# A change to a kernel

A Trainium2 kernel in raw Bass. Each change is traced through the code before it is run; then its result is given, and at the end why.

## The inputs

From the reference program:

~~~python
kernel_name = 'mk_gnn_preln_d4_gnn_r16_ca5f5a'
~~~

The reference program's inputs, by name, type and shape:

~~~text
x: float32 [6250, 128]
src: int32 [206250]
dst: int32 [206250]
edge_attr_10: float32 [206250, 10]
edge_weight: float32 [206250]
L0_gnn_weight: float32 [128, 128]
L0_gnn_bias: float32 [128]
L0_gnn_gamma: float32 [128]
L0_gnn_beta: float32 [128]
L1_gnn_Wq: float32 [128, 128]
L1_gnn_bq: float32 [128]
L1_gnn_Wk: float32 [128, 128]
L1_gnn_bk: float32 [128]
L1_gnn_Wv: float32 [128, 128]
L1_gnn_bv: float32 [128]
L1_gnn_We: float32 [128, 10]
L1_gnn_Wskip: float32 [128, 128]
L1_gnn_bskip: float32 [128]
L1_gnn_gamma: float32 [128]
L1_gnn_beta: float32 [128]
L2_gnn_W: float32 [128, 128]
L2_gnn_b: float32 [128]
L3_gnn_W: float32 [128, 128]
L3_gnn_W_self: float32 [128, 128]
~~~

## The kernel

This version passes the check below. Parts that the changes do not touch are left out, as marked.

~~~python
from contextlib import ExitStack
import concourse.bass as bass
from concourse import mybir
f32, bf16, i32, i16 = mybir.dt.float32, mybir.dt.bfloat16, mybir.dt.int32, mybir.dt.int16
ALU = mybir.AluOpType
ACT = mybir.ActivationFunctionType
AX = mybir.AxisListType
ENG = mybir.EngineType
P = 128
CH = 16
GR = 4
AR = 8
TABLES = 8
MASKED = 1.0e30
NOTHING = 1.0e29
LN_EPS = BN_EPS = 1e-5
def gnn_kernel(nc, x, src, dst, ea, ew, w0, b0, g0, be0, wq, bq, wk, bk, wv, bv, we, wskip, bskip,
               g1, be1, w2, b2, w3, wself, out):
    N, F = x.shape
    E = src.shape[0]
    ED = ea.shape[1]
    assert F == P
    W = (N + P - 1) // P
    NP = W * P
    T = (E + P - 1) // P
    assert T % GR == 0
    GN = T // GR + W - 1
    PB = (GN * GR + P - 1) // P
    PC = PB * P
    GQ = PC // GR
    NCH = PC // CH
    assert NCH % 2 == 0
    X1 = 1 + ED
    FX = F + X1
    XP = 3 * X1
    XX = 3 * XP
    SCALE = float(F) ** -0.5
    FAR = 1 << 13
    assert FAR >= NP + P
    FULL = N // P
    REST = N - FULL * P
    BLK = [(b, min(4, W - b)) for b in range(0, W, 4)]
    NB = len(BLK)
    QB = [(b, min(3, W - b)) for b in range(0, W, 3)]
    NQ = len(QB)
    assert N % 2 == 0
    FW = N // 2
    FP = T + FW - 1
    NBK = (FP + 63) // 64
    FB = NBK // 2
    assert FB * P == FP and FP == NBK * 64
    FA = (FW + P - 1) // P
    J = 2 * W
    HB = 16
    NPL = NBK // 4
    NPRE = NBK - NPL
    PRE_CH = NPRE * 4
    PRE_N = PRE_CH * 4
    ALL_CH = NBK * 4
    ALL_N = ALL_CH * 4
    AK = W + 2
    def dram(name, shape, dt):
        return nc.dram_tensor(name, shape, dt).ap()
    W1 = W + 1
    ROWS = P * W1
    def by_partition(t):
        return t.rearrange("(p w) f -> p w f", p=P)
# ... lines 68 to 85 left out
    with ctx:
        def sb(name, shape, dt=f32):
            return ctx.enter_context(nc.sbuf_tensor(name, shape, dt))
        def sem(name):
            return ctx.enter_context(nc.semaphore(name))
        X = sb("X", [P, W, F])
        NH = max(W * F, CH * FX + CH * P + GR * P + AR * FX)
        NR1 = max((3 * W * FX + 1) // 2, 5 * CH * P, 4 * PC, FB * 2 * P, (3 * W * P + 1) // 2, 2 * TABLES * 4 * P)
        hflat = sb("H", [P, NH])[:, :]
        H = hflat[:, 0:W * F].rearrange("p (w f) -> p w f", f=F)
        HT = sb("HT", [P, max(NP, 2 * P * ED + PC, 2 * PC, 3 * CH * P)])[:, :]
        accflat = sb("ACC", [P, max(W * FX, 2 * PC + FW + 1, 4 * PC, 3 * FP // 2)])[:, :]
        ACC = accflat[:, 0:W * FX].rearrange("p (w f) -> p w f", f=FX)
        r1 = sb("R1", [P, NR1])[:, :]
        R2 = sb("R2", [P, 2 * CH * P], f32)
        G = sb("G", [P, CH, FX])
# ... lines 102 to 127 left out
        WT = sb("WT", [P, 3, P])
        C = sb("C", [P, FX])
        VX = sb("VX", [P, X1])
        VXT = sb("VXT", [X1, P])
        xbias = sb("xbias", [X1, 1])
        r2b = R2[:, :].bitcast(bf16)
        def pairs(ap):
            return ap.rearrange("p (b e) -> p b e", e=P)
# ... lines 136 to 141 left out
        at = 2 * P * ED
# ... lines 143 to 159 left out
        W1F = FW + 1
        in_window, before_window = (hflat[:, k * W1F:(k + 1) * W1F] for k in range(2))
        starts = accflat[:, 2 * PC:2 * PC + W1F]
        number, count, total, start, order = (R2[:, P + k:P + k + 1] for k in range(5))
        at = P + 5
# ... lines 165 to 175 left out
        at = 0
# ... lines 177 to 183 left out
        at = (at + FA * FB + 1) // 2
# ... lines 185 to 196 left out
        assert at + NBK <= 2 * CH * P
        fine_rows = r1[:, 0:FB * 2 * P].rearrange("p (b k e) -> p b k e", k=2, e=P)
        fine_dst, fine_src = fine_rows[:, :, 0, :], fine_rows[:, :, 1, :]
        fine_sw = HT[:, 0:FB * P].rearrange("p (b e) -> p b e", e=P)
        cb, r1b, htb = accflat.bitcast(bf16), r1.bitcast(bf16), HT.bitcast(bf16)
        val_c, sl_c = cb[:, 0:FP], cb[:, FP:2 * FP]
        under = r1b[:, 0:2 * FP].rearrange("p (k q) -> p k q", k=2)
# ... lines 204 to 216 left out
        h_rem = accflat[:, 0:W * F].rearrange("p (w f) -> p w f", f=F)
        QT = accflat[:, 0:NP]
        QK = QT.rearrange("p (w n) -> p w n", n=P)
        QX3 = r1b[0:X1, 0:3 * NP].rearrange("p (i m) -> p i m", i=3)
        q_rem = l2[0:X1, 0:2 * 4 * P].rearrange("p (u m) -> p u m", u=2)
        at = 0
        GT = r1[:, at:at + 2 * GR * P].rearrange("p (u j e) -> p u j e", u=2, j=GR)
        at += 2 * GR * P
        GX = r1[0:XX, at:at + AR * GR * P // 2].bitcast(bf16).rearrange("p (u m) -> p u m", u=AR)
        at += AR * GR * P // 2
        masked = r1[:, at:at + 3 * GR * P].rearrange("p (k m) -> p k m", k=3)
        BEHIND = at + 3 * GR * P
        assert BEHIND <= NR1
        penalty = r2b[:, 2 * CH * P:4 * CH * P].rearrange("p (u j e) -> p u j e", u=2, j=CH)
        G_att = [G[:, :, :], hflat[:, 0:CH * FX].rearrange("p (j f) -> p j f", f=FX)]
        at = CH * FX
        locrow = hflat[:, at:at + CH * P].bitcast(bf16).rearrange("p (u m) -> p u m", u=2)
        at += CH * P
        ET = hflat[:, at:at + GR * P].rearrange("p (j n) -> p j n", n=P)
        at += GR * P
        sums = hflat[:, at:at + AR * FX].rearrange("p (j f) -> p j f", f=FX)
        assert at + AR * FX <= NH
        queries = R2[:, 0:AR * P].rearrange("p (j n) -> p j n", n=P)
        extras = [l2[0:XX, j * P // 2:(j + 1) * P // 2].bitcast(bf16) for j in range(AR)]
        winrow = R2[:, 0:PC // 2].bitcast(i16)
        EXT = r1[0:X1, 0:NP]
        FG = (FB + 3) // 4
        ew_rows = l2[:, 0:2 * 4 * P].rearrange("p (u j e) -> p u j e", u=2, j=4)
        w_parts = cols_pc[:, PC:PC + 3 * 2 * P].bitcast(bf16).rearrange("p (k m) -> p k m", k=3)
        at = FP + (NBK * W + 1) // 2
        w_rem = accflat[:, at:at + 4 * P]
        assert at + 4 * P <= accflat.shape[1] and PC + 6 * P <= cols_pc.shape[1]
        BW_load = [o[:, 0:NP] for o in (accflat, r1)]
        assert FP // 2 + J * HB // 2 <= cols_pc.shape[1] and 5 * J * HB <= 4 * CH * P
        hot_s2 = G[:, :, :].rearrange("p j f -> p (j f)")[:, 0:P * HB].bitcast(bf16).rearrange("p (u g j q) -> p u g j q", u=2, g=HB // 2, j=P)
        ramp2 = G[:, :, :].rearrange("p j f -> p (j f)")[:, P * HB:P * HB + P].bitcast(bf16).rearrange("p (j q) -> p j q", q=2)
        pieces = [r2b[:, k * J * HB:(k + 1) * J * HB] for k in range(5)] + [cols_pc.bitcast(bf16)[:, FP:FP + J * HB]]
        hot_w = [[o.rearrange("p (g j q) -> p g j q", g=HB // 2, j=J) for o in pieces[3 * u:3 * u + 3]] for u in range(2)]
        hot_v2 = l2[:, 0:J * HB // 2].bitcast(bf16).rearrange("p (g j q) -> p g j q", g=HB // 2, j=J)
        h_node = l2[:, J * HB // 2:J * HB // 2 + 2 * P].rearrange("p (u f) -> p u f", u=2)
        columns2 = cols_pc[:, 0:320].bitcast(bf16).rearrange("p (u k q) -> p u k q", u=2, k=5)
        at = 0
        pieces_a = []
        for _ in range(7):
            pieces_a.append(accflat[:, at:at + J * HB // 2].bitcast(bf16).rearrange("p (g j q) -> p g j q", g=HB // 2, j=J))
            at += J * HB // 2
        hot_wa, hot_va = [pieces_a[0:3], pieces_a[3:6]], pieces_a[6]
        ramp_a = accflat[:, at:at + P].bitcast(bf16).rearrange("p (j q) -> p j q", q=2)
        at += P
        columns_a = accflat[:, at:at + 320].bitcast(bf16).rearrange("p (u k q) -> p u k q", u=2, k=5)
        at += 320
        assert at <= accflat.shape[1]
        staged = [HT[0:J, k * HB * P:(k + 1) * HB * P] for k in range(3)]
        staged2 = [hflat[0:J, k * HB * P:(k + 1) * HB * P] for k in range(3)]
        assert 3 * HB * P <= NP
        at = BEHIND
        hot_sa = r1[:, at:at + P * HB].bitcast(bf16).rearrange("p (u g j q) -> p u g j q", u=2, g=HB // 2, j=P)
        at += P * HB
        assert at <= NR1 and NP == W * F
        H3T = r1[:, 0:NP]
        AGT = hflat[:, 0:NP]
        unordered = sb("unordered", [P, 1], i32)
        psum = ctx.enter_context(nc.psum_tensor("psum", [P, 8, 512], f32))
        def bank4(b):
            return psum[:, b, :].rearrange("p (k f) -> p k f", f=P)
        def dep(s):
            return psum[:, s // 3, (s % 3) * FX:(s % 3 + 1) * FX]
        words_p = psum[:, 4, 0:320].rearrange("p (u k) -> p u k", u=2)
        columns_p = psum[:, 4, 0:320].bitcast(bf16).rearrange("p (u k q) -> p u k q", u=2, k=5)
        words_a = columns_a.rearrange("p u k q -> p u (k q)").bitcast(i32)
        s_w = sem("weights_loaded")
        s_wt = sem("weights_transposed")
        s_wtc = sem("transposed_weights_copied")
        s_x = sem("x_loaded")
        s_iota = sem("iota_written")
        s_const = sem("constants_written")
        s_padd = sem("dst_table_filled")
# ... lines 294 to 354 left out
        s_use = sem("rows_used")
# ... lines 356 to 385 left out
        s_c = sem("correction_ready")
        s_et = sem("exponentials_transposed")
        s_etc = sem("exponentials_copied")
        s_acc = sem("attention_added")
# ... lines 390 to 394 left out
        s_we = sem("weighted_adjacency_copied")
# ... lines 396 to 402 left out
        TAIL = T * P - E
        assert 0 < TAIL and 0 < REST
        def fills(t, fill, m, end):
            for r0, r1_, c0 in [(T - 1, T, (P - TAIL) * m)] + [(r, min(r + P, end), 0) for r in range(T, end, P)]:
                for c in range(c0, P * m, P):
                    n = min(P, P * m - c)
                    yield t[r0:r1_, c:c + n], fill[0:r1_ - r0, 0:n]
# ... lines 410 to 412 left out
        WEIGHTS = 16 * (7 + 1 + 9 + 3)
        DST_PADS, PADS, ATTR_PADS = 16 * (1 + len(dst_fills)), 16 * (2 + len(src_ew_fills)), 16 * (1 + len(attr_fills))
        def load_windows(eng, first, n):
            return nc.values_load_multi_w_load_instructions(
                win[0:1, bass.ds(first, n)], engines=[eng], min_val=0, max_val=W - 1,
                skip_runtime_bounds_check_because="a count of at most W - 1 boundaries")[1]
        def load_flag(eng):
            return nc.values_load_multi_w_load_instructions(
                unordered[0:1, 0:1], engines=[eng], min_val=0, max_val=P,
                skip_runtime_bounds_check_because="a count of partitions")[1][0]
        assert PC % CH == 0 and GN >= 2 * AR
        def slot(p):
            return G_att[p // CH % 2][:, p % CH, :]
        def load_places(first, n):
            return nc.values_load_multi_w_load_instructions(
                put[0:1, bass.ds(first, n)], engines=[ENG.SP], min_val=0, max_val=W + AR - 1,
                skip_runtime_bounds_check_because="a window's number, or one of the places after them")[1]
        COLS_READY = 16 * (2 + FG)
        STEPS = GN + 5
        assert 2 * STEPS - 5 >= PRE_N
        LATE = NPL * 16
        SENDS = NB * (NPRE - 2)
        def builds_until(n):
            return PRE_N + min(LATE, (LATE * n + SENDS - 1) // SENDS)
        def builds_after(n):
            return range(builds_until(n), builds_until(n + 1))
        def one_hots_at(q):
            return 4 * (q - PRE_CH) * SENDS // LATE - 9
        def one_hots_before(n):
            return [(q, k) for q in range(PRE_CH, ALL_CH) for k in range(5) if one_hots_at(q) + 2 * k == n]
        @block.sync
        def _(sp):
# ... lines 445 to 504 left out
            def load_rows(c):
                if c >= 2:
                    sp.wait_ge(s_mem, c - 1)
                rows = loc_p[c * CH:(c + 1) * CH, :].rearrange("(a j) e -> a (j e)", a=1)
                sp.dma_start(locrow[:, c % 2, :], rows.broadcast_to([P, CH * P])).then_inc(s_lr[c % 2], 16)
            def load_attrs(m):
                if m >= 4:
                    sp.wait_ge(s_use, 2 * m - 6)
                h = m % 2 * CH // 2
                sp.dma_start(G_att[m // 2 % 2][:, h:h + CH // 2, F + 1:FX],
                             ea_p[m * CH // 2:(m + 1) * CH // 2, :].rearrange("j (e a) -> e j a", a=ED)).then_inc(s_ea[m % 4], 16)
            def load_queries(k):
                if k >= AR:
                    sp.wait_ge(s_row, k - AR + 1)
                number = numbers[k % GR]
                sp.dma_start(queries[:, k % AR, :], q_d[:, bass.ds(number, 1), :].rearrange("p a c -> p (a c)")).then_inc(s_qw[k % AR], 16)
                extra = x_d.rearrange("i a (w n) -> (i a) w n", n=P)[:, bass.ds(number, 1), :].broadcast_to([XP, 3, P])
                sp.dma_start(extras[k % AR], extra).then_inc(s_qw[k % AR], 16)
                parts = ea_x[k].rearrange("r j e -> r (j e)").unsqueeze(0).broadcast_to([3, XP, GR * P])
                sp.dma_start(GX[:, k % AR, :], parts).then_inc(s_qw[k % AR], 16)
            def put_sums(k):
                sp.wait_ge(s_acc, k + 1)
                sp.dma_start(sums_d.rearrange("(w n) f -> n w f", n=P)[:, bass.ds(places[k % GR], 1), :].rearrange("n a f -> n (a f)"),
                             sums[:, k % AR, :]).then_inc(s_fl[k % AR], 16)
# ... lines 529 to 541 left out
            def load_columns(i):
                o = columns_a if i < NPRE else columns2
                if i not in (0, 1, NPRE, NPRE + 1):
                    sp.wait_ge(s_wo, 4 * i - 4)
                sp.dma_start(o[:, i % 2], cols_d[:, :, 64 * i:64 * i + 64]).then_inc(s_pc[i % 2], 16)
            def store_pairs(c):
                sp.wait_ge(s_we, 4 * c + 4)
                o = (staged if c < PRE_CH else staged2)[c % 3]
                sp.dma_start(bw_d[c // 4][HB * (c % 4):HB * (c % 4 + 1)].rearrange("q m c -> m q c"),
                             o.rearrange("m (q c) -> m q c", c=P)).then_inc(s_bst[c % 3], 16)
# ... lines 552 to 554 left out
            AHEAD = 8
# ... lines 556 to 573 left out
            for k in range(AR):
                sp.wait_ge(s_fl[k], 16 * len(range(k, GN, AR)))
            sp.wait_ge(s_wb, PRE_N)
            for k in range(3):
                sp.wait_ge(s_bst[k], 16 * len(range(k, PRE_CH, 3)))
            for c in range(4):
                w0_, w1_ = 4 * (NB * c // 4), min(W, 4 * (NB * (c + 1) // 4))
                sp.dma_start(ACC[:, w0_:w1_, :], sums_d[w0_ * P:w1_ * P, :].rearrange("(w n) f -> n w f", n=P)).then_inc(s_ea[c], 16)
            sp.wait_ge(s_acc, GN)
            sp.dma_start(HT[:, 0:NP], turned_d).then_inc(s_x, 16)
            for i in (NPRE, NPRE + 1):
                load_columns(i)
            def load_block(i):
                if i >= 2:
                    sp.wait_ge(s_tm, NB * (i - 1))
                if i >= NPRE:
                    for k in range(3):
                        sp.wait_ge(s_bst[k], 16 * len(range(k, 4 * i + 4, 3)))
                sp.dma_start(BW_load[i % 2], bw_d[i].rearrange("q (d w) c -> (q d) (w c)", d=2)).then_inc(s_al[i % 2], 16)
# ... lines 593 to 622 left out
        def _(pool):
            pool.iota(iota_i[:, :], [[1, P]], base=0, channel_multiplier=0).then_inc(s_iota, 1)
            pool.iota(iota_p[:, :], [[0, 1]], base=0, channel_multiplier=1).then_inc(s_iota, 1)
            pool.memset(hflat[:, 0:2 * W1F], 0.0).then_inc(s_iota, 1)
            pool.wait_ge(s_place, 1)
            with pool.If(load_flag(ENG.Pool) > 0):
# ... lines 629 to 671 left out
            def gather_attrs(k):
                if k == 0:
                    pool.wait_ge(s_pade, ATTR_PADS)
                    pool.wait_ge(s_hsplit, 1)
                if k >= 2:
                    pool.wait_ge(s_eaw[k % 2], 16 * (k // 2))
                    pool.wait_ge(s_arl, 2 * k - 3)
                tile = bass.IndirectOffsetOnAxis(ap=toff[:, k:k + 1], axis=0)
                pool.indirect_dma_start(out=rows_ea[:, k % 2, :], out_offset=None, in_=ea_t, in_offset=tile).then_inc(s_eag[k % 2], 16)
            def gather_weights(r):
                g = r // 4
                if g >= 2:
                    pool.wait_ge(s_ft, 2 * FG + g - 1)
                tile = bass.IndirectOffsetOnAxis(ap=toff_f[:, r:r + 1], axis=0)
                pool.indirect_dma_start(out=ew_rows[:, g % 2, r % 4, :], out_offset=None, in_=ew_t, in_offset=tile).then_inc(s_hx[g % 2], 16)
            def add_nodes(l):
                for b in range(NBK):
                    first = pool.value_load(node0[0:1, b:b + 1], min_val=0, max_val=2 * FW - 2)
                    pool.wait_ge(s_me, l * NBK + b + 1)
                    if l * NBK + b > 0:
                        pool.wait_ge(s_pd, 16 * (l * NBK + b))
                    pool.dma_start(agg_d[l][bass.ds(first, P), :], node_s[:, b % 2, :], accum_op=ALU.add).then_inc(s_pd, 16)
                    if l == 0 and b % 4 == 3 and b // 4 < PB:
                        gather_attrs(b // 4)
                    if l == 0 and b < FB:
                        gather_weights(b)
# ... lines 698 to 702 left out
            for p in range(GN * GR):
                if p % GR == 0 and p >= 2 * CH:
                    pool.wait_ge(s_use, p // GR - 2 * CH // GR + 1)
                edge = bass.IndirectOffsetOnAxis(ap=idx_c[:, p:p + 1], axis=0)
                pool.indirect_dma_start(out=slot(p)[:, 0:F], out_offset=None, in_=table, in_offset=edge).then_inc(s_g[p // GR % 8], 16)
            pool.wait_ge(s_acc, GN)
            pool.wait_ge(s_tab, 48)
            for b in range(NBK):
# ... lines 711 to 716 left out
        def _(v):
            steps = [0]
            def step(ins):
                steps[0] += 1
                ins.then_inc(s_d, 1)
                v.wait_ge(s_d, steps[0])
            def tt(o, a, b, op):
                return v.tensor_tensor(o, a, b, op)
            def ts(o, a, s1, s2, op0, op1=ALU.bypass):
                return v.tensor_scalar(o, a, s1, s2, op0, op1)
            def reduce(o, a, op=ALU.add):
                return v.tensor_reduce(out=o, in_=a, op=op, axis=AX.X)
# ... lines 729 to 766 left out
            def placing(done, base, k, m):
                n = [0]
                def do(ins):
                    n[0] += 1
                    ins.then_inc(done, 1)
                    v.wait_ge(done, base + k * m + n[0])
                return do
# ... lines 774 to 885 left out
            PG = (PB + 3) // 4
# ... lines 887 to 936 left out
            def pair_one_hots(q):
                u, at = q % 2, slice(q * HB, (q + 1) * HB)
                if q >= 2:
                    v.wait_ge(s_bm, 2 * q - 2)
                twos = "p (g q) -> p g q"
                tt(hot_s[:, u], sl_c[:, at].rearrange(twos, q=2).unsqueeze(2).broadcast_to([P, HB // 2, P, 2]),
                   ramp.unsqueeze(1).broadcast_to([P, HB // 2, P, 2]), ALU.is_equal)
                tt(hot_v[:, u], val_c[:, at].rearrange(twos, q=2).unsqueeze(2).broadcast_to([P, HB // 2, J, 2]),
                   ramp[:, 0:J, :].unsqueeze(1).broadcast_to([P, HB // 2, J, 2]), ALU.is_equal).then_inc(s_o1, 1)
            def add_parts(l, b):
                n = l * NBK + b
                v.wait_ge(s_ag, n + 1)
                if n >= 2:
                    v.wait_ge(s_mg, n - 1)
                ts(merge_s[:, b % 2, :], iota[:, :], mcol[:, b:b + 1], None, ALU.is_equal)
                reduce(sum_s[:, b % 2, :], psum[:, 4 + b % 2, 0:3 * F].rearrange("p (k f) -> p f k", k=3)).then_inc(s_zr, 1)
# ... lines 953 to 963 left out
            def attr_rest(k):
                v.wait_ge(s_ahm, 2 * k + 1)
                tt(ea_rem, rows_ea[:, k % 2, :].rearrange("p (e a) -> p a e", a=ED), ea_parts[:, 0, 1:X1, :], ALU.subtract).then_inc(s_arl, 1)
            def attr_low(k):
                v.wait_ge(s_ahm, 2 * k + 2)
                tt(ea_parts[:, 2, 1:X1, :], ea_rem, ea_parts[:, 1, 1:X1, :], ALU.subtract).then_inc(s_arl, 1)
            def weight_parts(g):
                n = min(4, FB - 4 * g) * P
                v.wait_ge(s_fts, FG + g + 1)
                tt(w_rem[:, 0:n], psum[:, 7, 0:n], w_parts[:, 0, 0:n], ALU.subtract).then_inc(s_ftv, 1)
                v.wait_ge(s_ftv, FG + 2 * g + 1)
                step(v.tensor_copy(w_parts[:, 1, 0:n], w_rem[:, 0:n]))
                tt(w_parts[:, 2, 0:n], w_rem[:, 0:n], w_parts[:, 1, 0:n], ALU.subtract).then_inc(s_ftv, 1)
# ... lines 977 to 1061 left out
            def mask_rows(c):
                v.wait_ge(s_lr[c % 2], 16 * (c // 2 + 1))
                ts(penalty[:, c % 2], pairs(locrow[:, c % 2, :]), row[:, 0:1], MASKED, ALU.not_equal, ALU.mult).then_inc(s_mem, 1)
            def hot_step(q, k):
                i = q // 4
                beside = q < PRE_CH
                u, at = q % 2, slice(q % 4 * HB, (q % 4 + 1) * HB)
                columns = (columns_p if beside else columns2)[:, i % 2, :, at]
                hs = (hot_sa if beside else hot_s2)[:, u]
                hv = hot_va if beside else hot_v2
                hw = (hot_wa if beside else hot_w)[u]
                rp = ramp_a if beside else ramp2
                twos = "p (g q) -> p g q"
                if k == 0:
                    if q % 4 == 0:
                        v.wait_ge(s_pc[i % 2], 16 * (i // 2 + 1))
                        if beside:
                            step(ts(words_p[:, i % 2].bitcast(i32), words_a[:, i % 2], 0, None, ALU.logical_shift_right))
                    if q >= 2:
# ... lines 1081 to 1083 left out
                elif k == 1:
                    if q >= 1:
                        v.wait_ge(s_wo, q)
                    tt(hv, columns[:, 0].rearrange(twos, q=2).unsqueeze(2).broadcast_to([P, HB // 2, J, 2]),
                       rp[:, 0:J, :].unsqueeze(1).broadcast_to([P, HB // 2, J, 2]), ALU.is_equal).then_inc(s_hv, 1)
                else:
                    if k == 2:
                        v.wait_ge(s_hv, q + 1)
                    ins = tt(hw[k - 2], hv, columns[:, k].rearrange(twos, q=2).unsqueeze(2).broadcast_to([P, HB // 2, J, 2]), ALU.mult)
                    if k == 4:
                        ins.then_inc(s_wo, 1)
            v.wait_ge(s_qd, 32 * NB)
            step(v.tensor_copy(ramp_a, iota[:, :].unsqueeze(2).broadcast_to([P, P, 2])))
            mask_rows(0)
            for k in range(GN + 5):
                p, q = k - 1, k - 4
                if p in range(GN):
                    if p:
                        v.wait_ge(s_min, p)
                    tt(oldm[:, p % CH:p % CH + 1], newm[:, (p - 1) % CH:(p - 1) % CH + 1], anew[:, p:p + 1], ALU.max).then_inc(s_nmo, 1)
                if q in range(GN):
                    v.wait_ge(s_use, q + 1)
                    v.wait_ge(s_c, q + 1)
                    if q:
                        v.wait_ge(s_acc, q)
                    if q >= AR:
                        v.wait_ge(s_fl[q % AR], 16 * (q // AR))
                    v.scalar_tensor_tensor(sums[:, q % AR, :], sums[:, (q - 1) % AR, :], corr[:, q % CH:q % CH + 1],
                                           psum[:, 6, 0:FX], ALU.mult, ALU.add).then_inc(s_acc, 1)
                if p in range(GN):
                    v.wait_ge(s_row, p + 1)
                    if p >= 3:
                        v.wait_ge(s_et, p - 2)
                    if p * GR % CH == 0:
                        v.wait_ge(s_mem, p * GR // CH + 1)
                    v.wait_ge(s_nmo, p + 1)
                    at = p * GR % CH
                    v.tensor_tensor_reduce(out=masked[:, p % 3, :], in0=psum[:, 3, :],
                                           in1=penalty[:, p * GR // CH % 2, at:at + GR, :].rearrange("p j e -> p (j e)"),
                                           scale=1.0, scalar=oldm[:, p % CH:p % CH + 1],
                                           op0=ALU.add, op1=ALU.min, accum_out=newm[:, p % CH:p % CH + 1]).then_inc(s_min, 1)
                    if k % 4 == 2 and (k // 4 + 1) * CH < GN * GR:
                        mask_rows(k // 4 + 1)
                    v.wait_ge(s_min, p + 1)
                    ts(dif[:, p % CH:p % CH + 1], newm[:, p % CH:p % CH + 1], oldm[:, p % CH:p % CH + 1], stay[:, p:p + 1],
                       ALU.subtract, ALU.min).then_inc(s_dif, 1)
                if k < 2 * PRE_CH:
                    for j in range(2) if k % 2 == 0 else range(2, 5):
                        hot_step(k // 2, j)
            v.wait_ge(s_acc, GN)
            den = lns[:, 0, :]
            for b, (w0_, n) in enumerate(BLK):
                c = next(c for c in range(4) if b < NB * (c + 1) // 4)
                if b == NB * c // 4:
                    at = slice(w0_, min(W, 4 * (NB * (c + 1) // 4)))
                    v.wait_ge(s_ea[c], 16 * len(range(c, (GN + 1) // 2, 4)) + 16)
                    step(ts(den[:, at], ACC[:, at, F], 1.0e-37, None, ALU.max))
                    step(v.reciprocal(den[:, at], den[:, at]))
                o = ACC[:, w0_:w0_ + n, :]
                tt(o, o, den[:, w0_:w0_ + n].unsqueeze(2).broadcast_to([P, n, FX]), ALU.mult).then_inc(s_agn, 1)
            v.wait_ge(s_agn, NB)
            batch_norm(1, 1, cols[:, 5:6], cols[:, 6:7])
# ... lines 1146 to 1148 left out
            def add_sources(n):
                w0_, k = BLK[n % NB]
                o = HT[:, w0_ * P:(w0_ + k) * P]
                v.wait_ge(s_tm, n + 1)
                if n < NB:
                    v.tensor_copy(o, psum[:, 5 + n % 3, 0:k * P]).then_inc(s_ta, 1)
                else:
                    v.wait_ge(s_ta, n - NB + 1)
                    tt(o, o, psum[:, 5 + n % 3, 0:k * P], ALU.add).then_inc(s_ta, 1)
# ... lines 1158 to 1162 left out
            def add_blocks(use):
                for b, (w0_, n) in enumerate(BLK):
                    v.wait_ge(s_mo, use * NB + b + 1)
                    o = X[:, w0_:w0_ + n, :]
                    tt(o, o, bank4(2 + b % 2)[:, 0:n, :], ALU.add).then_inc(s_moc, 1)
                v.wait_ge(s_moc, (use + 1) * NB)
            add_blocks(2)
# ... lines 1170 to 1182 left out
        def _(t):
            def mm(o, lhs_t, rhs, start=True, stop=True):
                return nc.tensor.matmul(o, lhs_t, rhs, start=start, stop=stop)
            t.wait_ge(s_w, WEIGHTS)
            t.wait_ge(s_const, 1)
            for k, m in enumerate((2, 3, 4)):
                nc.tensor.transpose(bank4(6)[:, k, :], Wm[:, m, :], ident[:, :])
            mm(psum[:, 4, 0:FX], Wm[:, 1, :], C[:, :])
            mm(psum[:, 4, FX:FX + 1], C[:, 0:F], cols[:, 3:4])
            mm(psum[0:X1, 4, FX + 1:FX + 2], C[:, F:FX], cols[:, 3:4])
# ... lines 1193 to 1223 left out
            PG = (PB + 3) // 4
            def to_columns(a, rows):
                for g in range(PG):
                    n = min(4, PB - 4 * g)
                    for j in range(n):
                        last_ins = nc.tensor.transpose(bank4(g)[:, j, :], rows[:, 4 * g + j, :], ident[:, :])
                    last_ins.then_inc(s_pt, 1)
# ... lines 1231 to 1254 left out
            def build(b, u):
                n = 8 * b + u
                if u % 2 == 0:
                    t.wait_ge(s_o1, n // 2 + 1)
                if n >= 2:
                    t.wait_ge(s_ev, n - 1)
                for k in range(8):
                    q = 8 * (u % 2) + k
                    last_ins = mm(psum[:, 2 * (u % 2) + k // 4, k % 4 * P:k % 4 * P + J],
                                  hot_s[:, n // 2 % 2, q // 2, :, q % 2], hot_v[:, n // 2 % 2, q // 2, :, q % 2])
                last_ins.then_inc(s_bm, 1)
            def aggregate(l, b, block, windows):
                for w in windows:
                    last_ins = mm(psum[:, 4 + b % 2, 0:3 * F], block[:, w, :], H3[:, w, :, :].rearrange("p k f -> p (k f)"),
                                  start=w == 0, stop=w == W - 1)
                if w == W - 1:
                    last_ins.then_inc(s_ag, 1)
            def merge(l, b):
                n = l * NBK + b
                t.wait_ge(s_zr, n + 1)
                if l == 0 and n >= 1:
                    t.wait_ge(s_me, n)
                if l == 1:
                    t.wait_ge(s_me, n - 1)
                mm(psum[:, 6 + b % 2 * l, 0:F], merge_s[:, b % 2, :], sum_s[:, b % 2, :]).then_inc(s_mg, 1)
            def transposes(use, view, given=None, rows=P):
                t.wait_ge(s_trc, use * NB)
                for b, (w0_, n) in enumerate(BLK):
                    if given is not None:
                        t.wait_ge(given, b + 1)
                    if b >= 2:
                        t.wait_ge(s_trc, use * NB + b - 1)
                    for j in range(n):
                        last_ins = nc.tensor.transpose(bank4(b % 2)[0:rows, j, :], view(w0_ + j), ident[:, :])
                    last_ins.then_inc(s_tr, 1)
            def products(use, emit):
                t.wait_ge(s_moc, use * NB)
                for b, (w0_, n) in enumerate(BLK):
                    if b >= 2:
                        t.wait_ge(s_moc, use * NB + b - 1)
                    emit(2 + b % 2, w0_, n).then_inc(s_mo, 1)
            def transposes_back(l):
                t.wait_ge(s_bn, l + 1)
                for b, (w0_, n) in enumerate(BLK):
                    if b >= 2:
                        t.wait_ge(s_btc, l * NB + b - 1)
                    for j in range(n):
                        w = w0_ + j
                        m = min(P, N - w * P)
                        last_ins = nc.tensor.transpose(bank4(4 + b % 2)[0:m, j, :], HT[:, w * P:w * P + m], ident[:, :])
                    last_ins.then_inc(s_bt, 1)
            def turn_weights(g):
                n = min(4, FB - 4 * g)
                t.wait_ge(s_hx[g % 2], 16 * sum(min(4, FB - 4 * h) for h in range(g % 2, g + 1, 2)))
                if g >= 1:
                    t.wait_ge(s_ftv, FG + 2 * g - 1)
                for j in range(n):
                    last_ins = nc.tensor.transpose(bank4(7)[:, j, :], ew_rows[:, g % 2, j, :], ident[:, :])
                last_ins.then_inc(s_ft, 1)
            for b in range(NBK + 2):
# ... lines 1315 to 1330 left out
            t.wait_ge(s_trc, NB)
            products(0, lambda bank, w, n: mm(psum[:, bank, 0:n * P], Wm[:, 0, :], HT[:, w * P:(w + n) * P]))
            transposes_back(0)
            t.wait_ge(s_h, 2)
            t.wait_ge(s_btc, NB)
            transposes(1, lambda w: H[:, w, :])
            t.wait_ge(s_trc, 2 * NB)
            for b, (w0_, n) in enumerate(BLK):
                if b >= 2:
                    t.wait_ge(s_qx, 2 * b - 3)
                    t.wait_ge(s_qh, 2 * b - 2)
                mm(psum[:, 4 + b % 2, 0:n * P], C[:, 0:F], HT[:, w0_ * P:(w0_ + n) * P])
                mm(psum[0:X1, 6 + b % 2, 0:n * P], C[:, F:FX], HT[:, w0_ * P:(w0_ + n) * P]).then_inc(s_q, 1)
            t.wait_ge(s_qx, 2 * NB)
            t.wait_ge(s_qh, 2 * NB)
            t.wait_ge(s_att, 1)
            def build_weighted(n):
                beside = n < PRE_N
                q, i = n // 4, n % 4
                hs, hw = (hot_sa, hot_wa) if beside else (hot_s2, hot_w)
                bank = (1, 2, 7)[n % 3] if beside else n % 3
                if i == 0:
                    t.wait_ge(s_wo, q + 1)
                if n >= 3:
                    t.wait_ge(s_we, n - 2)
                for k in range(4):
                    r = 4 * i + k
                    for part in range(3):
                        last_ins = mm(bank4(bank)[0:J, k, :], hw[q % 2][part][:, r // 2, :, r % 2],
                                      hs[:, q % 2, r // 2, :, r % 2], start=part == 0, stop=part == 2)
                last_ins.then_inc(s_wb, 1)
            for k in range(STEPS):
                if k - 4 in range(GN):
                    t.wait_ge(s_etc, k - 3)
                    if k % 2 == 0:
                        t.wait_ge(s_ea[(k - 4) // 2 % 4], 16 * ((k - 4) // 8 + 1))
                    if k >= 5:
                        t.wait_ge(s_acc, k - 4)
                    for j in range(GR):
                        last_ins = mm(psum[:, 6, 0:FX], ET[:, j, :], slot(GR * (k - 4) + j), start=j == 0, stop=j == GR - 1)
                    last_ins.then_inc(s_use, 1)
                if k - 3 in range(GN):
                    t.wait_ge(s_exp, k - 2)
                    if k >= 4:
                        t.wait_ge(s_etc, k - 3)
                    for j in range(GR):
                        last_ins = nc.tensor.transpose(bank4(5)[:, j, :], masked[:, (k - 3) % 3, j * P:(j + 1) * P], ident[:, :])
                    last_ins.then_inc(s_et, 1)
                if 2 * k - 5 in range(PRE_N):
                    build_weighted(2 * k - 5)
                if k - 1 in range(GN):
                    t.wait_ge(s_gt, k)
                    if k >= 2:
                        t.wait_ge(s_min, k - 1)
                    t.wait_ge(s_qw[(k - 1) % AR], 48 * ((k - 1) // AR + 1))
                    o = psum[:, 3, :]
                    mm(o, extras[(k - 1) % AR], GX[:, (k - 1) % AR, :], stop=False)
                    last_ins = mm(o, queries[:, (k - 1) % AR, :], GT[:, (k - 1) % 2, :, :].rearrange("p j e -> p (j e)"), start=False)
                    last_ins.then_inc(s_row, 1)
                if k in range(GN):
# ... lines 1391 to 1393 left out
                    for j in range(GR):
                        last_ins = nc.tensor.transpose(bank4(0)[:, j, :], slot(GR * k + j)[:, 0:F], ident[:, :])
                    last_ins.then_inc(s_t, 1)
                if 2 * k - 4 in range(PRE_N):
                    build_weighted(2 * k - 4)
            transposes(2, lambda w: ACC[:, w, 0:F], s_agn)
            transposes(3, lambda w: ACC[:, w, F:FX], rows=X1)
            t.wait_ge(s_trc, 4 * NB)
            def attention_out(bank, w, n):
                nodes = slice(w * P, (w + n) * P)
                o = psum[:, bank, 0:n * P]
                mm(o, WT[:, 0, :], AGT[:, nodes], stop=False)
                mm(o, VXT[:, :], EXT[:, nodes], start=False, stop=False)
                return mm(o, WT[:, 1, :], HT[:, nodes], start=False)
# ... lines 1408 to 1412 left out
            def send(n):
                w0_, k = BLK[n % NB]
                b = n // NB
                if n % NB == 0:
                    t.wait_ge(s_hx[b % 2], 16 * sum(min(4, FB - 4 * h) for h in range(b % 2, FG, 2)) + 16 * (b // 2 + 1))
                    t.wait_ge(s_al[b % 2], 16 * (b // 2 + 1))
                if n >= 3:
                    t.wait_ge(s_ta, n - 2)
                mm(psum[:, 5 + n % 3, 0:k * P], h_node[:, b % 2, :], BW_load[b % 2][:, w0_ * P:(w0_ + k) * P]).then_inc(s_tm, 1)
# ... lines 1422 to 1425 left out
            t.wait_ge(s_ta, NB * NBK)
            def scattered_out(bank, w, n):
                for j in range(n):
                    o = bank4(bank)[:, j, :]
                    mm(o, HT[:, (w + j) * P:(w + j + 1) * P], WT[:, 2, :], stop=False)
                    ins = mm(o, ones[0:1, :], b2row[:, :], start=False)
                return ins
# ... lines 1433 to 1447 left out
            t.wait_ge(s_trc, 6 * NB)
            def plain_out(bank, w, n):
                for j in range(n):
                    o = bank4(bank)[:, j, :]
                    mm(o, HT[:, (w + j) * P:(w + j + 1) * P], Wm[:, 5, :], stop=False)
                    ins = mm(o, H3T[:, (w + j) * P:(w + j + 1) * P], Wm[:, 6, :], start=False)
                return ins
            products(3, plain_out)
        @block.scalar
        def _(act):
            def activation(o, a, f, **kw):
                return nc.scalar.activation(o, a, f, **kw)
# ... lines 1460 to 1462 left out
            for o, m in ((C[:, F:F + 1], bk), (VX[:, 0:1], bv), (cols[:, 0:1], b0), (cols[:, 1:2], g0),
                         (cols[:, 2:3], be0), (cols[:, 3:4], bq), (cols[:, 4:5], bskip), (cols[:, 5:6], g1),
                         (cols[:, 6:7], be1)):
                act.dma_start(o, m.rearrange("(p a) -> p a", a=1)).then_inc(s_w, 16)
            act.dma_start(C[:, F + 1:FX], we).then_inc(s_w, 16)
            act.dma_start(VX[:, 1:X1], we).then_inc(s_w, 16)
            act.dma_start(b2row[:, :], b2.rearrange("(a n) -> a n", a=1)).then_inc(s_w, 16)
# ... lines 1470 to 1474 left out
            activation(VXT[:, :], psum[0:X1, 5, 0:P], ACT.Copy)
            activation(WT[:, :, :], bank4(6)[:, 0:3, :], ACT.Copy).then_inc(s_wtc, 1)
            act.wait_ge(s_const, 1)
            act.dma_start(ea_t.rearrange("r (e a) -> (r e) a", a=ED)[0:E, :], ea).then_inc(s_pade, 16)
# ... lines 1479 to 1485 left out
            def layer_norm(l):
                act.wait_ge(s_lnc, l + 1)
                activation(HT[:, 0:NP], hflat[:, 0:NP], ACT.Square).then_inc(s_lnq, 1)
                act.wait_ge(s_lnv, l + 1)
                activation(lns[:, 2, :], lns[:, 1, :], ACT.Sqrt).then_inc(s_lns, 1)
            layer_norm(0)
            for g in range((FB + 3) // 4):
                n = min(4, FB - 4 * g)
                act.wait_ge(s_ft, 2 * g + 2)
                activation(sl_c[:, 4 * g * P:(4 * g + n) * P], psum[:, 2 + g % 2, 0:n * P], ACT.Copy).then_inc(s_fts, 1)
            act.wait_ge(s_dg, 1)
            activation(dinv[:, :], dinv[:, :], ACT.Sqrt).then_inc(s_dgr, 1)
            def copy_nodes(l, b):
                n = l * NBK + b
                act.wait_ge(s_mg, n + 1)
                if n >= 2:
                    act.wait_ge(s_pd, 16 * (n - 1))
                activation(node_s[:, b % 2, :], psum[:, 6 + b % 2 * l, 0:F], ACT.Copy).then_inc(s_me, 1)
            def attr_high(k):
                act.wait_ge(s_eag[k % 2], 16 * (k // 2 + 1))
                if k >= 1:
                    act.wait_ge(s_axw, 16 * GR * k)
                activation(ea_parts[:, 0, 1:X1, :], rows_ea[:, k % 2, :].rearrange("p (e a) -> p a e", a=ED), ACT.Copy).then_inc(s_ahm, 1)
            def attr_middle(k):
                act.wait_ge(s_arl, 2 * k + 1)
                activation(ea_parts[:, 1, 1:X1, :], ea_rem, ACT.Copy).then_inc(s_ahm, 1)
            def weights_high(g):
                n = min(4, FB - 4 * g) * P
                act.wait_ge(s_ft, 2 * FG + g + 1)
                if g >= 1:
                    act.wait_ge(s_vs, 16 * (2 + g))
                activation(w_parts[:, 0, 0:n], psum[:, 7, 0:n], ACT.Copy).then_inc(s_fts, 1)
            act.wait_ge(s_h, 1)
            activation(H3[:, :, 0, :], H, ACT.Copy).then_inc(s_hhi, 1)
            for b in range(NBK + 2):
                for u in range(8):
# ... lines 1522 to 1527 left out
                    if b < NBK:
# ... lines 1529 to 1535 left out
                        activation(adj[:, b % 2, :, 16 * u:16 * u + 16].rearrange("p w (q d) -> p w q d", d=2),
                                   units.rearrange("p q (d w) -> p w q d", d=2), ACT.Copy).then_inc(s_ev, 1)
                    if u == 5 and b >= 2:
                        copy_nodes(0, b - 2)
            def copy_blocks(use, o, rows=P):
                for b, (w0_, n) in enumerate(BLK):
                    act.wait_ge(s_tr, use * NB + b + 1)
                    activation(o[:, w0_ * P:(w0_ + n) * P], psum[0:rows, b % 2, 0:n * P], ACT.Copy).then_inc(s_trc, 1)
            def sum_products(use, o, func, bias):
                for b, (w0_, n) in enumerate(BLK):
                    end = min((w0_ + n) * P, N)
                    act.wait_ge(s_mo, use * NB + b + 1)
                    activation(o[:, w0_ * P:end], psum[:, 2 + b % 2, 0:end - w0_ * P], func, bias=bias,
                               accum_out=bsum[:, b:b + 1]).then_inc(s_moc, 1)
            def batch_norm(l, func, scratch):
                act.wait_ge(s_bnc, l + 1)
                activation(scratch[:, 0:N], HT[:, 0:N], ACT.Square, bias=bns[:, 1:2], accum_out=bns[:, 2:3]).then_inc(s_bnq, 1)
                act.wait_ge(s_bnv, l + 1)
                activation(bns[:, 3:4], bns[:, 3:4], ACT.Sqrt).then_inc(s_bns, 1)
                act.wait_ge(s_bna, l + 1)
                activation(HT[:, 0:N], HT[:, 0:N], func, bias=bns[:, 5:6], scale=bns[:, 4:5]).then_inc(s_bn, 1)
# ... lines 1557 to 1560 left out
            act.wait_ge(s_axw, 16 * GR * PB)
            batch_norm(0, ACT.Relu, hflat)
            layer_norm(1)
            copy_blocks(1, HT)
            for b, (w0_, n) in enumerate(BLK):
                act.wait_ge(s_q, b + 1)
                activation(QX3[:, 0, w0_ * P:(w0_ + n) * P], psum[0:X1, 6 + b % 2, 0:n * P], ACT.Identity,
                           bias=xbias[:, 0:1]).then_inc(s_qh, 1)
                activation(QT[:, w0_ * P:(w0_ + n) * P], psum[:, 4 + b % 2, 0:n * P], ACT.Identity,
                           bias=cols[:, 7:8]).then_inc(s_qh, 1)
            act.wait_ge(s_att, 1)
            act.wait_ge(s_qd, 32 * NB)
            oldm, newm, dif, corr = (att[:, k, :] for k in range(4))
            def copy_weighted(n):
                act.wait_ge(s_wb, n + 1)
                if n == 0:
                    act.wait_ge(s_x, 48)
                c, i = n // 4, n % 4
                if i == 0 and c >= 3:
                    act.wait_ge(s_bst[c % 3], 16 * (c // 3))
                o = (staged if n < PRE_N else staged2)[c % 3]
                activation(o[:, i * 4 * P:(i + 1) * 4 * P], psum[0:J, (1, 2, 7)[n % 3] if n < PRE_N else n % 3, :], ACT.Copy).then_inc(s_we, 1)
            for k in range(STEPS):
                if k - 3 in range(GN):
                    act.wait_ge(s_et, k - 2)
                    if k >= 4:
                        act.wait_ge(s_use, k - 3)
                    activation(ET, bank4(5), ACT.Copy).then_inc(s_etc, 1)
                if k - 2 in range(GN):
                    p = k - 2
                    act.wait_ge(s_min, p + 1)
                    e = masked[:, p % 3, :]
                    activation(e, e, ACT.Exp, bias=newm[:, p % CH:p % CH + 1], scale=-1.0).then_inc(s_exp, 1)
                    act.wait_ge(s_dif, p + 1)
                    activation(corr[:, p % CH:p % CH + 1], dif[:, p % CH:p % CH + 1], ACT.Exp).then_inc(s_c, 1)
                for n in (2 * k - 6, 2 * k - 5):
                    if n in range(PRE_N):
                        copy_weighted(n)
                if k in range(GN):
                    act.wait_ge(s_t, k + 1)
                    if k >= 2:
                        act.wait_ge(s_row, k - 1)
                    activation(GT[:, k % 2], bank4(0), ACT.Copy).then_inc(s_gt, 1)
            for k in range(3):
                act.wait_ge(s_bst[k], 16 * len(range(k, PRE_CH, 3)))
            copy_blocks(2, AGT)
# ... lines 1607 to 1611 left out
            act.wait_ge(s_tab, 48)
            for m in range(PRE_N, ALL_N):
                copy_weighted(m)
            layer_norm(3)
            act.wait_ge(s_h, 4)
            activation(H3[:, :, 0, :], H, ACT.Copy).then_inc(s_hhi, 1)
            for b in range(NBK):
                copy_nodes(1, b)
            copy_blocks(4, HT)
            copy_blocks(5, H3T)
_INS = ["x", "src", "dst", "edge_attr_10", "edge_weight", "L0_gnn_weight", "L0_gnn_bias", "L0_gnn_gamma",
# ... lines 1623 to 1625 left out
def kernel(**inputs):
# ... lines 1627 to 1632 left out
    for name in _INS:
        a = _np.ascontiguousarray(inputs[name])
        arrays[f"in_{name}_dram"] = a
        args.append(nc.dram_tensor(f"in_{name}_dram", a.shape, _mybir.dt.from_np(a.dtype), kind="ExternalInput").ap())
    shape = inputs["x"].shape
    args.append(nc.dram_tensor("out_0_dram", shape, _mybir.dt.float32, kind="ExternalOutput").ap())
# ... lines 1639 to 1642 left out
~~~

## The check

Each version is built for the chip and then run in the instruction-level simulator with its race detector on. The run must end, and the outputs must be finite and agree with the reference within bounds. A version can fail by a data race, a semaphore race, a deadlock, NaN or inf, wrong values, a read of memory that it has not written, or a refusal by the build. The simulator fills memory that was never written with NaN and refuses most reads of bytes that still belong to an earlier tile. The race detector takes semaphore waits and drains, with what follows from them, as order. Queue order serves between TensorE's matmuls and transposes, except in the row-tile case below; on another engine it does not order a compute instruction's write after an earlier compute instruction's read, whatever the distance. It also counts as data races, when nothing orders them, two engines on one PSUM bank and 32-partition quadrant, reads included; two matmuls from different row tiles of one tiling mode into one bank and quadrant; and two Pool instructions in which different Q7 cores both read or both write the same 16 partitions, the cores being counted from each operand's start partition. A wait on an engine's compute instruction covers its earlier compute instructions. Most reads of SBUF or PSUM bytes last written under another tensor's name are refused, padding included.

## Change 1, to the kernel above

~~~diff
--- before.py
+++ after.py
@@ -232,7 +232,7 @@
         at = CH * FX
         locrow = hflat[:, at:at + CH * P].bitcast(bf16).rearrange("p (u m) -> p u m", u=2)
         at += CH * P
-        ET = hflat[:, at:at + GR * P].rearrange("p (j n) -> p j n", n=P)
+        ET = [o.rearrange("p (j n) -> p j n", n=P) for o in (hflat[:, at:at + GR * P], r1[:, BEHIND + P * HB:BEHIND + P * HB + GR * P])]
         at += GR * P
         sums = hflat[:, at:at + AR * FX].rearrange("p (j f) -> p j f", f=FX)
         assert at + AR * FX <= NH
@@ -271,7 +271,7 @@
         assert 3 * HB * P <= NP
         at = BEHIND
         hot_sa = r1[:, at:at + P * HB].bitcast(bf16).rearrange("p (u g j q) -> p u g j q", u=2, g=HB // 2, j=P)
-        at += P * HB
+        at += P * HB + GR * P
         assert at <= NR1 and NP == W * F
         H3T = r1[:, 0:NP]
         AGT = hflat[:, 0:NP]
@@ -1109,7 +1109,7 @@
                     if q >= AR:
                         v.wait_ge(s_fl[q % AR], 16 * (q // AR))
                     v.scalar_tensor_tensor(sums[:, q % AR, :], sums[:, (q - 1) % AR, :], corr[:, q % CH:q % CH + 1],
-                                           psum[:, 6, 0:FX], ALU.mult, ALU.add).then_inc(s_acc, 1)
+                                           psum[:, 6 + q % 2, 0:FX], ALU.mult, ALU.add).then_inc(s_acc, 1)
                 if p in range(GN):
                     v.wait_ge(s_row, p + 1)
                     if p >= 3:
@@ -1348,11 +1348,11 @@
                 beside = n < PRE_N
                 q, i = n // 4, n % 4
                 hs, hw = (hot_sa, hot_wa) if beside else (hot_s2, hot_w)
-                bank = (1, 2, 7)[n % 3] if beside else n % 3
+                bank = 1 + n % 2 if beside else n % 3
                 if i == 0:
                     t.wait_ge(s_wo, q + 1)
-                if n >= 3:
-                    t.wait_ge(s_we, n - 2)
+                if n >= 2:
+                    t.wait_ge(s_we, n - 1 if beside else max(PRE_N, n - 2))
                 for k in range(4):
                     r = 4 * i + k
                     for part in range(3):
@@ -1364,10 +1364,10 @@
                     t.wait_ge(s_etc, k - 3)
                     if k % 2 == 0:
                         t.wait_ge(s_ea[(k - 4) // 2 % 4], 16 * ((k - 4) // 8 + 1))
-                    if k >= 5:
-                        t.wait_ge(s_acc, k - 4)
+                    if k >= 6:
+                        t.wait_ge(s_acc, k - 5)
                     for j in range(GR):
-                        last_ins = mm(psum[:, 6, 0:FX], ET[:, j, :], slot(GR * (k - 4) + j), start=j == 0, stop=j == GR - 1)
+                        last_ins = mm(psum[:, 6 + k % 2, 0:FX], ET[k % 2][:, j, :], slot(GR * (k - 4) + j), start=j == 0, stop=j == GR - 1)
                     last_ins.then_inc(s_use, 1)
                 if k - 3 in range(GN):
                     t.wait_ge(s_exp, k - 2)
@@ -1579,13 +1579,13 @@
                 if i == 0 and c >= 3:
                     act.wait_ge(s_bst[c % 3], 16 * (c // 3))
                 o = (staged if n < PRE_N else staged2)[c % 3]
-                activation(o[:, i * 4 * P:(i + 1) * 4 * P], psum[0:J, (1, 2, 7)[n % 3] if n < PRE_N else n % 3, :], ACT.Copy).then_inc(s_we, 1)
+                activation(o[:, i * 4 * P:(i + 1) * 4 * P], psum[0:J, 1 + n % 2 if n < PRE_N else n % 3, :], ACT.Copy).then_inc(s_we, 1)
             for k in range(STEPS):
                 if k - 3 in range(GN):
                     act.wait_ge(s_et, k - 2)
-                    if k >= 4:
-                        act.wait_ge(s_use, k - 3)
-                    activation(ET, bank4(5), ACT.Copy).then_inc(s_etc, 1)
+                    if k >= 5:
+                        act.wait_ge(s_use, k - 4)
+                    activation(ET[(k + 1) % 2], bank4(5), ACT.Copy).then_inc(s_etc, 1)
                 if k - 2 in range(GN):
                     p = k - 2
                     act.wait_ge(s_min, p + 1)
~~~

### Trace

1. The diff in order.
 - `ET` becomes a list of two views: the old one in `hflat`, and a new one at `r1[:, BEHIND + P*HB : +GR*P]`.
 - The bound after `hot_sa` grows by `GR * P`.
 - DVE's `scalar_tensor_tensor` reads PSUM bank `6 + q % 2` instead of 6.
 - `build_weighted` and `copy_weighted` move from banks (1, 2, 7) to `1 + n % 2` while `n < PRE_N`. The PE wait on `s_we` becomes `n - 1`, or `max(PRE_N, n - 2)` later.
 - The PE sum matmul writes bank `6 + k % 2`, reads `ET[k % 2]`, and waits `s_acc >= k - 5` from k = 6.
 - ACT writes `ET[(k + 1) % 2]` and waits `s_use >= k - 4` from k = 5.

2. Space. BEHIND = 2·4·128 + 8·4·128/2 + 3·4·128 = 1024 + 2048 + 1536 = 4608 columns. `hot_sa` ends at 4608 + 2048 = 6656, and the new view is 6656:7168. NR1 is at least `5 * CH * P` = 10240, so `assert at <= NR1` holds and R1 does not grow. The view rearranges to [128, 4, 128] like the old one, and SBUF is legal for the ACT write and the PE read.

3. Who else holds R1 columns 6656:7168? `3 * HB * P <= NP` gives NP >= 6144, so `QX3`, 1.5·NP fp32 columns on X1 partitions, reaches at least 9216 and covers the view. ACT executes `act.wait_ge(s_qd, 32 * NB)` before the loop; `s_qd` is the query-store count, although its increments are left out. GT, GX, masked and `hot_sa` all end at or below 6656. The definitions of `l2`, `cols_pc` and similar views are partly left out, so a hidden alias of these columns cannot be excluded. Of the printed views, `fine_rows` covers them too; it is used well before the attention loop.

4. Who overwrites the view afterwards? `EXT`, `H3T` and `BW_load[1]` start at column 0 of r1 and end at NP = 6272, below 6656. The last PE read of `ET[1]` is in the sum matmuls at k <= GN + 3. PE issues `transposes(2)` and `transposes(3)` after them, and copies of their results wait on `s_tr`, which covers earlier PE instructions. The fill of EXT is left out, but it needs the results of `transposes(3)`. Loads into `BW_load[1]` must follow EXT's use in `attention_out`, later still.

5. ET parity. ACT at k = 3 (group 0) writes ET[4%2] = ET[0]; PE at k = 4 reads ET[0]. ACT at k = 4 writes ET[1]; PE at k = 5 reads ET[1]. At k = 20, ACT writes group 17 into ET[1], and PE at k = 21 reads ET[1]. The two sides agree throughout.

6. Can ACT overwrite ET while PE reads it? At ACT k = 5 (group 2) the buffer is ET[0], last read by group 0. The wait is `s_use >= 1`, and the count reaches 1 when group 0's matmuls complete. At k = 20 (group 17) the previous holder is group 15, and `s_use >= 16` is exactly its completion. At k = 4 ET[1] has no earlier reader. PE's read side keeps `t.wait_ge(s_etc, k - 3)`, group k - 4's copy. Bank 5 is single, and `s_etc >= k - 3` before group k - 3's transposes means group k - 4 has been copied. Each reuse has its own wait.

7. Banks 6 and 7. PE at k writes 6 + k%2 for q = k - 4, and DVE reads 6 + q%2, with equal parity. At k = 6 (q = 2) bank 6 was last read by q = 0, and `s_acc >= 1` proves that read is done. At k = 7, bank 7 needs q = 1 and the wait is 2. At k = 20, q = 16 reuses q = 14's bank and waits 15. DVE waits `s_use >= q + 1` before reading. Meanwhile PE can only write the other bank, so the Trainium skill's PSUM rule of guarding by bank and quadrant is kept. Each group starts with `start=j == 0`, so stale written-bits in bank 7 do not matter.

8. First use of bank 7, at k = 5. It was last used by the query extras `psum[0:X1, 6 + b % 2, ...]`, read before `t.wait_ge(s_qx, 2 * NB)` and `s_qh, 2 * NB`. No printed weighted work remains on 7.

9. Did the dropped `s_acc >= k - 4` order something else? PE's reads of masked follow `s_exp`, GT follows `s_gt`, bank 3 follows `s_min`, and hot tiles follow `s_wo`. `corr` is written by ACT after `s_dif`, which follows DVE's earlier reads in the 16-slot ring. Pool and SP reuse G slots by `s_use`, a PE count. `sums` slots are held by `s_fl` and DVE's own `s_acc`. ACT's looser `s_use` leaves GT with `s_row` and masked with DVE's `s_et >= p - 2`. Nothing is uncovered.

10. Weighted banks beside attention. n = 0 uses bank 1, n = 1 bank 2, n = 2 bank 1 with `s_we >= 1`: copy 0 done. n = 11 uses bank 2, last held by n = 9, and the wait is 10: copies 0 to 9 done. ACT's expression gives the same bank. Banks 1 and 2 meet neither 0, 3, 4, 5, 6 nor 7.

11. Handover to the late builds. n = PRE_N waits `s_we >= PRE_N`, so every beside copy is finished whatever the bank. n = PRE_N + 1 and PRE_N + 2 wait PRE_N as well; n = PRE_N + 3 waits PRE_N + 1, meaning the copy of n - 3 is done. `copy_weighted` supplies PRE_N inside its loop, since `2 * STEPS - 5 >= PRE_N`, so no late copy is needed for that value.

12. Does the tighter wait deadlock? PE at step k, last part, runs build 2k - 4 and needs `s_we >= 2k - 5`, hence copy 2k - 6. ACT does that copy in its step k before the GT copy. Its predecessors there need `s_et >= k - 2` (issued earlier in PE step k), `s_use >= k - 4`, and DVE's `s_min`/`s_dif` for group k - 2. DVE needs `s_row >= k - 1`, from PE step k - 1, and `s_use >= k - 4`, also from step k - 1. Build 2k - 6 was issued at the end of PE step k - 1. With k = 10: build 16 needs copy 14, and build 14 came at k = 9. Build 2k - 5 needs copy 2k - 7, in ACT step k - 1. No cycle.

13. Stores in that chain. With i = 0, copy 4c also waits `s_bst` for store c - 3, ready after copy 4c - 9, at ACT step 2c - 2, while copy 4c comes at step 2c + 3. That leaves five steps for SP. SP's loop order (lines 556 to 573) is left out; the printed helpers wait on `s_row`, `s_acc` and `s_use` for older groups.

14. After the loop. `transposes(2)` reuses banks 0 and 1. Its `given` wait on `s_agn` follows DVE's `s_ea` wait; those DMAs follow SP's `s_bst` waits, and those stores follow `s_we`, so ACT's last bank-1 copy is ordered. `send` first touches bank 7 at n = 2; its last reader is now DVE at an odd q, ordered before `s_agn`. Bank 6 is ordered alike.

15. Weighing. No fault follows from the printed lines. The riskiest new access is ACT's write of `ET[1]` in R1: its reuse is closed by `act.wait_ge(s_use, k - 4)`, and the old QX3 bytes by the `s_qd` wait. Remaining doubt is a hidden alias of R1 6656:7168 and SP's hidden order. The forecast is a pass.

Verdict before the run: it passes the check (chance of passing: 88 in 100).

### Result

The version passed the check. It also gave the right result on a Trainium2 chip.

## Why change 1 passed

A near version failed with a data race:

~~~text
PsumBankConflict: PSUM bank conflict (core 0): PE WRITE(psum) and the earlier DVE READ(psum) both use PSUM bank 6, partitions 0-31, and nothing orders them: the earlier instruction is DVE instruction #1048 and engine PE is only synchronized with DVE instructions through #1046.
[cut]
~~~

From that version to this one:

~~~diff
--- before.py
+++ after.py
@@ -272,6 +272,5 @@
         at = BEHIND
         hot_sa = r1[:, at:at + P * HB].bitcast(bf16).rearrange("p (u g j q) -> p u g j q", u=2, g=HB // 2, j=P)
-        at += P * HB
-        at += GR * P
+        at += P * HB + GR * P
         assert at <= NR1 and NP == W * F
         H3T = r1[:, 0:NP]
@@ -1111,5 +1110,5 @@
                         v.wait_ge(s_fl[q % AR], 16 * (q // AR))
                     v.scalar_tensor_tensor(sums[:, q % AR, :], sums[:, (q - 1) % AR, :], corr[:, q % CH:q % CH + 1],
-                                           psum[:, 6, q % 2 * 2 * P:q % 2 * 2 * P + FX], ALU.mult, ALU.add).then_inc(s_acc, 1)
+                                           psum[:, 6 + q % 2, 0:FX], ALU.mult, ALU.add).then_inc(s_acc, 1)
                 if p in range(GN):
                     v.wait_ge(s_row, p + 1)
@@ -1350,9 +1349,9 @@
                 q, i = n // 4, n % 4
                 hs, hw = (hot_sa, hot_wa) if beside else (hot_s2, hot_w)
-                bank = (1, 2, 7)[n % 3] if beside else n % 3
+                bank = 1 + n % 2 if beside else n % 3
                 if i == 0:
                     t.wait_ge(s_wo, q + 1)
-                if n >= 3:
-                    t.wait_ge(s_we, n - 2)
+                if n >= 2:
+                    t.wait_ge(s_we, n - 1 if beside else max(PRE_N, n - 2))
                 for k in range(4):
                     r = 4 * i + k
@@ -1369,5 +1368,5 @@
                         t.wait_ge(s_acc, k - 5)
                     for j in range(GR):
-                        last_ins = mm(psum[:, 6, k % 2 * 2 * P:k % 2 * 2 * P + FX], ET[k % 2][:, j, :], slot(GR * (k - 4) + j), start=j == 0, stop=j == GR - 1)
+                        last_ins = mm(psum[:, 6 + k % 2, 0:FX], ET[k % 2][:, j, :], slot(GR * (k - 4) + j), start=j == 0, stop=j == GR - 1)
                     last_ins.then_inc(s_use, 1)
                 if k - 3 in range(GN):
@@ -1581,5 +1580,5 @@
                     act.wait_ge(s_bst[c % 3], 16 * (c // 3))
                 o = (staged if n < PRE_N else staged2)[c % 3]
-                activation(o[:, i * 4 * P:(i + 1) * 4 * P], psum[0:J, (1, 2, 7)[n % 3] if n < PRE_N else n % 3, :], ACT.Copy).then_inc(s_we, 1)
+                activation(o[:, i * 4 * P:(i + 1) * 4 * P], psum[0:J, 1 + n % 2 if n < PRE_N else n % 3, :], ACT.Copy).then_inc(s_we, 1)
             for k in range(STEPS):
                 if k - 3 in range(GN):
~~~

The change lets PE start group k - 4's sum while DVE may still be reading the previous group's sum. The weakened wait `t.wait_ge(s_acc, k - 5)` proves only that the sum two groups back was read. Putting the two sums in different banks makes that enough: PE writes `psum[:, 6 + k % 2, 0:FX]` and DVE reads `psum[:, 6 + q % 2, 0:FX]`. At k = 6, bank 6 was last read for q = 0, and `s_acc >= 1` covers it. The outstanding read, q = 1, is in bank 7.

The near version had the same `k - 5` wait, but split bank 6 into two column halves, `k % 2 * 2 * P`. The message names a PE write and a DVE read in bank 6, partitions 0-31, with PE synchronized only through #1046 and the read at #1048. Likely these are the sum matmul and `scalar_tensor_tensor`. The rule, in the check and in the Trainium skill's PSUM rules, is per bank and quadrant; disjoint columns do not help. Before the change, `s_acc >= k - 4` kept the single bank safe.

Bank 7 became free because weighted builds moved to `1 + n % 2`, with reuse held by `s_we >= n - 1`. The skill describes such a collision as a hardware error; the near version on a chip is not run.

The trace in hindsight. Step 7 decided it: its counts at k = 6, 7 and 20 recount correctly, and it closes the very risk the near version hit. Step 10 recounts correctly too.

Step 11's reason is incomplete: "since `2 * STEPS - 5 >= PRE_N`". The ACT loop's last copy is 2·STEPS - 7, so PRE_N may be at most 2·STEPS - 6. That follows only because PRE_N, 16·NPRE, is even.

Step 4's "must follow EXT's use" quotes no closing line, and EXT's fill is left out. Steps 3 and 13 rested on left-out view definitions and SP's loop order. The pass shows that no race or foreign-name read, and no hang, arose from them in the simulated run; the chip run gave the right result.

To carry over. When a wait between a PSUM writer and a reader on another engine is loosened by one trip to double-buffer, check that the two buffers lie in different banks (or quadrants), not merely different columns, and recount the waits of whatever work gave up the second bank.
